# A change to a kernel

A Trainium2 kernel in raw Bass. Each change is traced through the code before it is run; then its result is given, and at the end why.

## The inputs

From the reference program:

~~~python
kernel_name = 'mk_vit_tower_d1_tok_img1024_r4_ebd50e'
~~~

The reference program's inputs, by name, type and shape:

~~~text
x: float32 [64, 3, 256, 256]
L0_tok_scharr: float32 [2, 1, 3, 3]
L0_attn_w: float32 [256]
L0_attn_u: float32 [256]
L0_attn_time_mix_k: float32 [1, 1, 256]
L0_attn_time_mix_v: float32 [1, 1, 256]
L0_attn_time_mix_r: float32 [1, 1, 256]
L0_attn_Wk: float32 [256, 256]
L0_attn_Wv: float32 [256, 256]
L0_attn_Wr: float32 [256, 256]
L0_attn_Wo: float32 [256, 256]
L0_ffn_Wg: float32 [8, 256]
L0_ffn_ln_scale: float32 [8, 256]
L0_ffn_ln_bias: float32 [8, 256]
L0_ffn_W1: float32 [8, 256, 64]
L0_ffn_b1: float32 [8, 64]
L0_ffn_W2: float32 [8, 64, 256]
L0_ffn_b2: float32 [8, 256]
~~~

## The kernel

This version passes the check below. Parts that the changes do not touch are left out, as marked.

~~~python
import concourse.bass as bass
from concourse import mybir
from contextlib import ExitStack
F32 = mybir.dt.float32
F32R = mybir.dt.float32r
BF16 = mybir.dt.bfloat16
ALU = mybir.AluOpType
ACT = mybir.ActivationFunctionType
AXIS_X = mybir.AxisListType.X
GRAY_WEIGHTS = (0.2989, 0.587, 0.114)
LN_EPS = 1e-5
NEVER = -1e38
BONUS_CAP = 40.0
MASK_OUT = -float(2 ** 40)
LOAD, GRAY, EDGE, WKV, PROJ, FFN = range(6)
UNROLL = 4
SETUP_PARAMS, SETUP_CONV = 7, 7
SETUP_PROJECTIONS, SETUP_EXPERTS, SETUP_ALL = 11, 22, 25
CLEARED_B2, CLEARED_IDENT, CLEARED_TAPS, CLEARED_MASK = 1, 3, 7, 17
# ... lines 20 to 27 stand in the diff
        return (self.u - stage) % n
    def count(self, stage, per_pair, k, back=0):
        v = self.j * (UNROLL * per_pair) + (per_pair * (self.u - stage - back) + k)
        return min(max(0, v), per_pair * self.pairs) if isinstance(v, int) else v
    def dma_count(self, stage, dmas, n=2, back=0):
        v = self.j * (UNROLL // n * 16 * dmas) + 16 * dmas * ((self.u - stage - back) // n + 1)
        return max(0, v) if isinstance(v, int) else v
def vision_layer(nc, x, scharr, w, u, time_mix_k, time_mix_v, time_mix_r, Wk, Wv, Wr, Wo,
                 Wg, ln_scale, ln_bias, W1, b1, W2, b2, out):
    B, NCOL, T, D = x.shape
    E, _, H = W1.shape
    P = 128
    PAIRS = B // 2
    HALF = T // P
    CH = D // P
    NB = HALF * 2
    NM = E * H // P
# ... lines 45 to 49 left out
    ROW_TILE = 32
# ... lines 51 to 56 left out
    with ExitStack() as ctx:
        def sb(name, shape, dt=F32):
            return ctx.enter_context(nc.sbuf_tensor(name, shape, dt))
        def sem(name):
            return ctx.enter_context(nc.semaphore(name))
# ... lines 62 to 70 left out
        v_sb = sb("v_sb", [P, NB, T])
# ... lines 72 to 74 left out
        num_state = sb("num_state", [P, NB, T + 1])
        fresh = sb("fresh", [P, NB, T + 1])
        decay = sb("decay", [P, NB, T + 1])
        bonus = sb("bonus", [P, NB, T])
# ... lines 79 to 83 left out
        normed2_t = sb("normed2_t", [P, CH, 2, T])
        normed2_hi, normed2_lo = [sb(f"normed2_{n}", [P, CH, 2, T], F32R) for n in ("hi", "lo")]
        route = sb("route", [P, NB, P], BF16)
        route_t = sb("route_t", [P, 2, T], BF16)
        hidden = sb("hidden", [P, NM, 2, T])
        stats = [sb(f"stats{i}", [P, NB, 6]) for i in range(2)]
        moments = [sb(f"moments{i}", [P, NB, 2]) for i in range(2)]
# ... lines 91 to 96 stand in the diff
        ident = sb("ident", [P, P])
        ident_bf = sb("ident_bf", [P, P], BF16)
        taps = sb("taps", [P, 3, ROW_TILE])
        conv_w = sb("conv_w", [P, 2, ROW_TILE])
        params = sb("params", [P, ROWS])
        w_t = [sb(f"w_{n}_t", [P, CH, D]) for n in "kvro"]
        wg_t = sb("wg_t", [P, CH, ROW_TILE])
# ... lines 104 to 112 left out
        cap = sb("cap", [P, 1])
# ... lines 114 to 116 left out
        w_raw = [(gate, bonus)[i // 2][:, 2 * (i % 2):2 * (i % 2) + 2, :] for i in range(4)]
# ... lines 118 to 120 left out
        b2_rest = edge[3][:, 3, :]
        b2_mid = den_state[:, 0, 0:128].bitcast(BF16)
        w1_scaled = resid[0][:, :, :].rearrange("p (a b) d -> p a (b d)", a=CH)
# ... lines 124 to 132 stand in the diff
        planes_in = [sem(f"planes_in{i}") for i in range(2)]
        s_zeros = sem("zeros")
        s_params_in, s_scharr_dj_in, s_borders = sem("params_in"), sem("scharr_dj_in"), sem("borders")
        s_wo_in = sem("wo_in")
        s_w_in, s_wg_in, s_w1_in, s_w2_in = sem("w_in"), sem("wg_in"), sem("w1_in"), sem("w2_in")
        s_b2_in = sem("b2_in")
        s_cleared, s_built = sem("cleared"), sem("built")
        s_dve_setup, s_act_setup, s_pe_setup = sem("dve_setup"), sem("act_setup"), sem("pe_setup")
        blue_in = [sem(f"blue_in{i}") for i in range(2)]
        s_red, s_green, s_turn = sem("red"), sem("green"), sem("turn")
        s_rows_loaded = sem("rows_loaded")
        stored = [sem(f"stored{i}") for i in range(4)]
        s_scaled = sem("scaled")
        s_edge_ps, s_abs, s_edge = sem("edge_ps"), sem("abs"), sem("edge_done")
        s_stats, s_moments, s_log_var, s_rstd = [[sem(f"{n}{i}") for i in range(2)] for n in (
            "stats", "moments", "log_var", "rstd")]
# ... lines 149 to 160 stand in the diff
        s_logits_ps, s_logits_t, s_logits = sem("logits_ps"), sem("logits_t_done"), sem("logits_done")
        s_best, s_hits, s_ranked, s_best_rank, s_route, s_route_ps, s_route_t = [sem(n) for n in (
            "best_done", "hits", "ranked", "best_rank_done", "route", "route_ps", "route_t")]
        s_hidden_ps, s_masked, s_hidden, s_y_ps, s_result = [sem(n) for n in (
            "hidden_ps", "masked", "hidden_done", "y_ps", "result_done")]
        def wait(eng, semaphore, value):
            if not isinstance(value, int) or value > 0:
                eng.wait_ge(semaphore, value)
        def gray_rows(buf, half):
            return gray_dram[buf, :, 1 + half * P:1 + (half + 1) * P, 1:D + 1].rearrange("i p w -> p i w")
        def run_steps(eng, step, setup_before={}):
# ... lines 172 to 186 left out
        def _(sp):
            def load_planes(j, c, buf):
                first = j * (UNROLL * 2) + 2 * c
# ... lines 190 to 194 left out
            def load_blue(j, c, buf):
                for half in range(HALF):
                    first = j * (UNROLL * 2) + 2 * c
# ... lines 198 to 233 left out
            def step(at):
                if at.has(LOAD) and not at.first():
                    wait(sp, s_green, at.count(LOAD, 16 * HALF, 16 * HALF, back=2))
                    load_planes(at.j, at.u, at.buf(LOAD))
                if at.has(LOAD) or at.has(GRAY):
                    wait(sp, s_edge_ps, at.count(LOAD, 4, 4, back=2))
# ... lines 240 to 243 left out
                if at.has(GRAY):
                    b = at.buf(GRAY)
                    wait(sp, s_green, at.count(GRAY, 16 * HALF, 16 * HALF))
                    for i in range(2):
# ... lines 248 to 253 left out
                        for k in range(2):
                            src = bass.AP(gray_dram.tensor, base + k * (ROW_TILE + 1) * PITCH,
                                          [[1, 3], [ROW_TILE * PITCH, TILES], [1, D]])
                            first = 3 * ROW_TILE + 3 * k
                            sp.dma_start(rows_in[first:first + 3, :, i, :], src).then_inc(s_rows_loaded, 16)
                if at.has(FFN):
                    b = at.buf(FFN, 4)
                    for half in range(HALF):
                        wait(sp, s_result, at.count(FFN, 2, half + 1))
                        first = at.j * (UNROLL * 2) + 2 * (at.u - FFN)
# ... lines 264 to 269 left out
        def _(pool):
# ... lines 271 to 314 left out
            def step(at):
# ... lines 316 to 333 left out
        def _(dve):
            own = [0]
            def done(ins):
                own[0] += 1
                ins.then_inc(s_dve_setup, 1)
                dve.wait_ge(s_dve_setup, own[0])
# ... lines 340 to 404 left out
            def edge_sum(half, at):
                if not at.has(EDGE):
                    return
                wait(dve, s_abs, at.count(EDGE, 4, 2 * half + 2))
                hh = edge[at.buf(EDGE, 4)][:, 2 * half:2 * half + 2, :].rearrange("p i w -> p (i w)")
                dve.tensor_tensor(hh, hh, abs_a[:, half, :], ALU.add).then_inc(s_edge, 1)
            def edge_stats(at):
                if not at.has(EDGE):
                    return
                wait(dve, s_edge, at.count(EDGE, 2, 2))
                for b in range(NB):
                    ins = dve.bn_stats(stats[0][:, b, :], edge[at.buf(EDGE, 4)][:, b, :])
                ins.then_inc(s_stats[0], 1)
            def resid_stats(at):
                if not at.has(PROJ):
                    return
                wait(dve, s_resid, at.count(PROJ, 2, 2))
                for b in range(NB):
                    ins = dve.bn_stats(stats[1][:, b, :], resid[at.buf(PROJ, 4)][:, b, :])
                ins.then_inc(s_stats[1], 1)
            def aggregate(i, stage, at):
                if not at.has(stage):
                    return
                for b in range(NB):
                    ins = dve.bn_aggr(moments[i][:, b, :], stats[i][:, b, :])
                ins.then_inc(s_moments[i], 1)
            def edge_shift(at):
                if not at.has(EDGE):
                    return
                wait(dve, s_rstd[0], at.count(EDGE, 1, 1))
                dve.scalar_tensor_tensor(out=neg_shift[:, :], in0=moments[0][:, :, 0], scalar=-1.0,
                                         in1=rstd[0][:, :], op0=ALU.mult, op1=ALU.mult).then_inc(s_shift, 1)
            def step_difference(at):
                if not at.has(EDGE):
                    return
                wait(dve, s_normed_t, at.count(EDGE, 2, 2))
                dve.tensor_tensor(step_diff[:, :, :], normed_t[:, :, 1:T + 1], normed_t[:, :, 0:T],
                                  ALU.subtract).then_inc(s_diff, 1)
            def mix(i, stage, mix_done, at):
# ... lines 444 to 454 left out
            def running_max(ct, at):
# ... lines 456 to 458 left out
                for i in range(2):
                    ins = dve.tensor_tensor_scan(
                        max_state[:, 2 * ct + i, 1:T + 1], neg_exp_w[:, ct:ct + 1].to_broadcast([P, T]),
                        bank[BANK_K[ct]][:, i * T:(i + 1) * T], NEVER, ALU.add, ALU.max)
                ins.then_inc(s_max, 1)
            def gap_of(ct, at):
                if not at.has(WKV):
                    return
                wait(dve, s_max, at.count(WKV, 2, 1 + ct))
                dve.tensor_tensor(gap[:, 2 * ct:2 * ct + 2, :], pair_view(bank[BANK_K[ct]]),
                                  max_state[:, 2 * ct:2 * ct + 2, 0:T], ALU.subtract).then_inc(s_gap, 1)
# ... lines 470 to 489 stand in the diff
                    return
                wait(dve, s_fresh_v, at.count(WKV, 1, 1))
                dve.tensor_tensor_scan(flat(num_state), flat(decay), flat(fresh), 0.0,
                                       ALU.mult, ALU.add).then_inc(s_num_state, 1)
            def bonus_values(at):
# ... lines 495 to 505 stand in the diff
                    return
                wait(dve, s_gate, at.count(WKV, 2, 2))
                wait(dve, s_num, at.count(WKV, 1, 1))
                dve.scalar_tensor_tensor(out=bonus[:, :, :], in0=gate[:, :, :], scalar=1.0, in1=bonus[:, :, :],
                                         op0=ALU.add, op1=ALU.mult).then_inc(s_gated, 1)
            def gated_wkv(at):
                if not at.has(PROJ):
                    return
                wait(dve, s_gated, at.count(PROJ, 1, 1))
                wait(dve, s_recip, at.count(PROJ, 1, 1))
                dve.tensor_tensor(rwkv[:, :, :], bonus[:, :, :], den[:, :, :], ALU.mult).then_inc(s_rwkv, 1)
            def residual(half, at):
# ... lines 518 to 520 left out
                if half == 0:
                    wait(dve, stored[b], at.dma_count(PROJ, HALF, n=4, back=4))
                wait(dve, s_wo_ps, at.count(PROJ, 2, half + 1))
                dve.tensor_tensor(resid[b][:, 2 * half:2 * half + 2, :], pair_view(bank[BANK_WO[half]]),
                                  edge[b][:, 2 * half:2 * half + 2, :], ALU.add).then_inc(s_resid, 1)
            def normalise2(at):
                if not at.has(PROJ):
                    return
                wait(dve, s_rstd[1], at.count(PROJ, 1, 1))
                for b in range(NB):
                    ins = dve.tensor_scalar(normed2[:, b, :], resid[at.buf(PROJ, 4)][:, b, :],
                                            moments[1][:, b, 0:1], rstd[1][:, b:b + 1], ALU.subtract, ALU.mult)
                ins.then_inc(s_normed2, 1)
            def normed2_low(ct, at):
                if not at.has(PROJ):
                    return
                wait(dve, s_normed2_t, at.count(PROJ, 2, ct + 1))
                dve.tensor_tensor(normed2_lo[:, ct, :, :], pair_view(bank[BANK_NORMED2[ct]]),
                                  normed2_hi[:, ct, :, :].bitcast(F32), ALU.subtract).then_inc(s_normed2_lo, 1)
            def best_logit(at):
                if not at.has(PROJ):
                    return
                wait(dve, s_logits, at.count(PROJ, 1, 1))
                dve.tensor_reduce(best[:, :], logits, AXIS_X, ALU.max).then_inc(s_best, 1)
            def best_hits(at):
                if not at.has(FFN):
                    return
                wait(dve, s_best, at.count(FFN, 1, 1))
                dve.tensor_tensor(rank[:, :, :], logits, best[:, :].unsqueeze(2).to_broadcast([P, NB, E]),
                                  ALU.is_equal).then_inc(s_hits, 1)
            def rank_hits(at):
                if not at.has(FFN):
                    return
                wait(dve, s_hits, at.count(FFN, 1, 1))
                dve.tensor_tensor(rank[:, :, :], rank[:, :, :], descending[:, :].unsqueeze(1).to_broadcast([P, NB, E]),
                                  ALU.mult).then_inc(s_ranked, 1)
            def first_hit(at):
                if not at.has(FFN):
                    return
                wait(dve, s_ranked, at.count(FFN, 1, 1))
                dve.tensor_reduce(best_rank[:, :], rank[:, :, :], AXIS_X, ALU.max).then_inc(s_best_rank, 1)
            def route_of(at):
                if not at.has(FFN):
                    return
                wait(dve, s_best_rank, at.count(FFN, 1, 1))
                groups = route[:, :, :].rearrange("p b (g e) -> p b g e", g=4)
                dve.tensor_tensor(groups[:, :, :, 0:E], rank[:, :, :].unsqueeze(2).to_broadcast([P, NB, 4, E]),
                                  best_rank[:, :].unsqueeze(2).unsqueeze(3).to_broadcast([P, NB, 4, E]),
                                  ALU.is_equal).then_inc(s_route, 1)
            def result(half, at):
                if not at.has(FFN):
                    return
                total = resid[at.buf(FFN, 4)][:, 2 * half:2 * half + 2, :]
# ... lines 574 to 617 stand in the diff
            def pair_view(ps):
                return ps[:, :].rearrange("p (i w) -> p i w", i=2)
            run_steps(dve, step, {2: setup_first, 3: setup_output_projection})
        @block.scalar
        def _(act):
# ... lines 623 to 631 stand in the diff
                    return
                wait(act, s_log_den, at.count(PROJ, 1, 1))
                act.activation(den[:, :, :], den[:, :, :], ACT.Exp, scale=-1.0).then_inc(s_recip, 1)
            def absolute(n, at):
                if not at.has(EDGE):
                    return
                half, c = divmod(n, 2)
                total = edge[at.buf(EDGE, 4)][:, 2 * half:2 * half + 2, :].rearrange("p i w -> p (i w)")
                wait(act, s_edge_ps, at.count(EDGE, 4, n + 1))
                act.activation((abs_a[:, half, :], total)[c], bank[BANK_EDGE[n]][:, :], ACT.Abs).then_inc(s_abs, 1)
            def scaled(c, at):
                if not at.has(GRAY):
                    return
                b = at.buf(GRAY)
                if c == 0:
                    wait(act, planes_in[b], at.dma_count(GRAY, 2 * HALF))
                act.activation(planes[b][:, :, c, :], planes[b][:, :, c, :], ACT.Copy,
                               scale=GRAY_WEIGHTS[c] / GRAY_WEIGHTS[2]).then_inc(s_scaled, 1)
            def copy_v(ct, at):
                if not at.has(WKV):
                    return
                wait(act, s_v_ps, at.count(WKV, 2, 1 + ct))
                act.activation(v_sb[:, 2 * ct:2 * ct + 2, :], pair_view(bank[BANK_V[ct]]), ACT.Copy).then_inc(s_v, 1)
            def fresh_arg(at):
                if not at.has(WKV):
# ... lines 657 to 662 stand in the diff
            def decay_arg(at):
                if not at.has(WKV):
# ... lines 665 to 683 stand in the diff
                for ct in range(CH):
                    seg = slice(2 * ct, 2 * ct + 2)
                    ins = act.activation(bonus[:, seg, :], gap[:, seg, :], ACT.Relu,
                                         bias=cap_less_u[:, ct:ct + 1], scale=-1.0)
                ins.then_inc(s_cap_arg, 1)
            def bonus_of(at):
# ... lines 690 to 696 stand in the diff
                wait(act, s_moments[i], at.count(stage, 1, 1))
                act.activation(log_var[i][:, :], moments[i][:, :, 1], ACT.Ln, bias=eps[:, i:i + 1],
                               scale=1.0 if i == 0 else 1.0 + LN_EPS).then_inc(s_log_var[i], 1)
                wait(act, s_log_var[i], at.count(stage, 1, 1))
                act.activation(rstd[i][:, :], log_var[i][:, :], ACT.Exp, scale=-0.5).then_inc(s_rstd[i], 1)
            def copy_route(at):
                if not at.has(FFN):
                    return
                wait(act, s_route_ps, at.count(FFN, 1, 1))
                act.activation(route_t[:, :, :].rearrange("p i t -> p (i t)"), route_ps, ACT.Copy).then_inc(s_route_t, 1)
            def gelu(m, at):
                if not at.has(FFN):
                    return
                if m == 0:
                    wait(act, s_masked, at.count(FFN, 1, 1))
                wait(act, s_hidden_ps, at.count(FFN, 4, m + 1))
                act.activation(hidden[:, m, :, :], pair_view(bank[BANK_HIDDEN[m]]), ACT.Gelu,
                               bias=b1_full[:, m:m + 1]).then_inc(s_hidden, 1)
            def gate_of(ct, at):
                if not at.has(WKV):
                    return
                wait(act, s_r_ps, at.count(WKV, 2, 1 + ct))
                act.activation(gate[:, 2 * ct:2 * ct + 2, :], pair_view(bank[BANK_R[ct]]), ACT.Tanh, scale=0.5
                               ).then_inc(s_gate, 1)
            def normalise(at):
                if not at.has(EDGE):
                    return
                wait(act, s_shift, at.count(EDGE, 1, 1))
                for b in range(NB):
                    ins = act.activation(normed[:, b, :], edge[at.buf(EDGE, 4)][:, b, :], ACT.Identity,
                                         bias=neg_shift[:, b:b + 1], scale=rstd[0][:, b:b + 1])
                ins.then_inc(s_normed, 1)
            def copy_normed2(ct, at):
                if not at.has(PROJ):
                    return
                act.activation(normed2_t[:, ct, :, :], pair_view(bank[BANK_NORMED2[ct]]), ACT.Copy
                               ).then_inc(s_normed2_t, 1)
            def copy_normed2_high(ct, at):
                if not at.has(PROJ):
                    return
                wait(act, s_normed2_ps, at.count(PROJ, 2, ct + 1))
                act.activation(normed2_hi[:, ct, :, :], pair_view(bank[BANK_NORMED2[ct]]), ACT.Copy)
            def copy_normed(ct, at):
                if not at.has(EDGE):
                    return
                wait(act, s_normed_ps, at.count(EDGE, 2, ct + 1))
                act.activation(normed_t[:, 2 * ct:2 * ct + 2, 1:T + 1], pair_view(bank[BANK_NORMED[ct]]),
                               ACT.Copy).then_inc(s_normed_t, 1)
            def copy_logits(at):
                if not at.has(PROJ):
                    return
# ... lines 748 to 787 stand in the diff
            act.wait_ge(s_dve_setup, SETUP_CONV)
            run_steps(act, step, {3: lambda: act.wait_ge(s_dve_setup, SETUP_PROJECTIONS)})
        @block.tensor
        def _(pe):
            def transposed_weights(i):
                for ct in range(CH):
                    for dt in range(CH):
# ... lines 795 to 804 left out
            pe.wait_ge(s_dve_setup, SETUP_CONV)
            def before_projections():
                pe.wait_ge(s_dve_setup, SETUP_PROJECTIONS)
# ... lines 808 to 813 left out
                for m in range(NM):
                    for ct in range(CH):
                        ins = pe.matmul(b1_ps[:, m * E:(m + 1) * E], w1_raw[:, ct, m * P:(m + 1) * P],
                                        params[:, ROW_BIAS + ct:ROW_B1:CH], start=(ct == 0), stop=(ct == CH - 1))
                ins.then_inc(s_pe_setup, 1)
            def before_experts():
                pe.wait_ge(s_w2_in, 16)
                pe.wait_ge(s_cleared, CLEARED_MASK)
            def convolve(n, at):
                if not at.has(EDGE):
# ... lines 824 to 831 stand in the diff
                                    conv_w[0:TAPS, c, :], rows, start=True, stop=True)
                ins.then_inc(s_edge_ps, 1)
            def project(i, ct, ps, ps_done):
                for kt in range(CH):
                    ins = pe.matmul(ps[:, :], w_t[i][:, kt, ct * P:(ct + 1) * P],
                                    mixed[i][:, 2 * kt:2 * kt + 2, :].rearrange("p i t -> p (i t)"),
                                    start=(kt == 0), stop=(kt == CH - 1))
                ins.then_inc(ps_done, 1)
            def project_k(ct, at):
                if not at.has(WKV):
                    return
# ... lines 843 to 875 stand in the diff
                                        rwkv[:, 2 * kt + i, half * P:(half + 1) * P], w_t[3][:, kt, :],
                                        start=(kt == 0), stop=(kt == CH - 1))
                ins.then_inc(s_wo_ps, 1)
# ... lines 879 to 884 stand in the diff
                        col = i * T + half * P
                        ins = pe.transpose(route_ps[:, col:col + P], route[:, 2 * half + i, :], ident_bf[:, :])
                ins.then_inc(s_route_ps, 1)
            def first_layer(m, at):
# ... lines 889 to 912 stand in the diff
                    for half in range(HALF):
                        col = i * T + half * P
                        ins = pe.transpose(ps[:, col:col + P], src[:, 2 * half + i, ct * P:(ct + 1) * P], ident[:, :])
                return ins
            def transpose_normed2(ct, at):
                if not at.has(PROJ):
                    return
# ... lines 920 to 934 stand in the diff
                if not at.has(PROJ):
                    return
                wait(pe, s_normed2_t, at.count(PROJ, 2, 2))
                for kt in range(CH):
                    for half in range(HALF):
                        for i in range(2):
                            q = 2 * half + i
                            ins = pe.matmul(bank[BANK_LOGITS_T][32 * q:32 * (q + 1), 0:P], wg_t[:, kt, :],
                                            normed2_t[:, kt, i, half * P:(half + 1) * P],
                                            start=(kt == 0), stop=(kt == CH - 1))
                ins.then_inc(s_logits_ps, 1)
# ... lines 946 to 960 stand in the diff
                    for m in range(NM):
                        pe.matmul(ps, hidden[:, m, i, rows], w2_sb[:, m, :], start=(m == 0), stop=False)
# ... lines 963 to 996 stand in the diff
_OUTS = [((64, 256, 256), 'float32')]
def kernel(**inputs):
# ... lines 999 to 1015 left out
~~~

## The check

Each version is built for the chip and then run in the instruction-level simulator with its race detector on. The run must end, and the outputs must be finite and agree with the reference within bounds. A version can fail by a data race, a semaphore race, a deadlock, NaN or inf, wrong values, a read of memory that it has not written, or a refusal by the build. The simulator fills memory that was never written with NaN and refuses most reads of bytes that still belong to an earlier tile.

## Change 1, to the kernel above

~~~diff
--- before.py
+++ after.py
@@ -20,8 +20,10 @@
 class Step:
     def __init__(self, j, u, pairs):
         self.j, self.u, self.pairs = j, u, pairs
+    def is_step(self, n):
+        return isinstance(self.j, int) and UNROLL * self.j + self.u == n
     def first(self):
-        return isinstance(self.j, int) and UNROLL * self.j + self.u == 0
+        return self.is_step(0)
     def has(self, stage):
         return not isinstance(self.j, int) or 0 <= UNROLL * self.j + self.u - stage < self.pairs
     def buf(self, stage, n=2):
@@ -91,6 +93,7 @@
         log_var = [sb(f"log_var{i}", [P, NB]) for i in range(2)]
         rstd = [sb(f"rstd{i}", [P, NB]) for i in range(2)]
         neg_shift = sb("neg_shift", [P, NB])
+        tick = sb("tick", [P, 1])
         best = sb("best", [P, NB])
         rank = sb("rank", [P, NB, E])
         best_rank = sb("best_rank", [P, NB])
@@ -124,9 +127,9 @@
         zeros = rows_in[:, :, :, :].rearrange("p t i w -> p (t i w)")[:, 0:8 * PITCH]
         w1_raw = hidden[:, 0:2, :, :].rearrange("p a b c -> p a (b c)")
         bank = [ctx.enter_context(nc.psum_tensor(f"bank{i}", [P, 512], F32)) for i in range(8)]
-        BANK_EDGE, BANK_WO, BANK_K, BANK_V, BANK_R = (3, 5, 1, 2), (0, 1), (7, 1), (4, 1), (3, 2)
-        BANK_HIDDEN, BANK_NORMED2, BANK_Y, BANK_NORMED = (4, 6, 7, 5), (4, 7), (3, 0), (7, 4)
-        BANK_LOGITS_T, BANK_LOGITS, BANK_ROUTE, BANK_W = 6, 4, 5, (4, 6, 7, 0)
+        BANK_EDGE, BANK_WO, BANK_K, BANK_V, BANK_R = (1, 4, 1, 3), (3, 1), (0, 5), (2, 0), (7, 6)
+        BANK_HIDDEN, BANK_NORMED2, BANK_Y, BANK_NORMED = (5, 6, 4, 1), (5, 2), (1, 7), (0, 3)
+        BANK_LOGITS_T, BANK_LOGITS, BANK_ROUTE, BANK_W = 4, 6, 4, (5, 6, 7, 7)
         logits = bank[BANK_LOGITS][:, 0:P].rearrange("p (b e) -> p b e", b=NB)[:, :, 0:E]
         route_ps = bank[BANK_ROUTE][:, 0:256].bitcast(BF16)
         params_ps, wg_ps, b1_ps = bank[0][:, 0:ROWS], bank[6][:, 0:CH * E], bank[6][:, 64:64 + NM * E]
@@ -149,12 +152,12 @@
         s_shift, s_normed, s_normed_ps, s_normed_t = sem("shift"), sem("normed"), sem("normed_ps"), sem("normed_t")
         s_diff, s_mix_k, s_mix_v, s_mix_r = sem("diff"), sem("mix_k"), sem("mix_v"), sem("mix_r")
         s_k_ps, s_v_ps, s_r_ps, s_v, s_gate = sem("k_ps"), sem("v_ps"), sem("r_ps"), sem("v"), sem("gate")
-        s_max, s_gap, s_fresh_arg, s_decay_arg, s_cap_arg, s_fresh, s_bonus = [sem(n) for n in (
-            "max_done", "gap_done", "fresh_arg", "decay_arg", "cap_arg", "fresh_done", "bonus_done")]
+        s_max, s_gap, s_fresh_arg, s_decay_arg, s_cap_arg, s_decay = [sem(n) for n in (
+            "max_done", "gap_done", "fresh_arg", "decay_arg", "cap_arg", "decay_done")]
         s_den_state, s_den, s_fresh_v, s_num_state = [sem(n) for n in (
             "den_state_done", "den_done", "fresh_v_done", "num_state_done")]
-        s_log_den, s_recip, s_bonus_v, s_num, s_gated, s_rwkv = [sem(n) for n in (
-            "log_den", "recip", "bonus_v", "num", "gated", "rwkv_done")]
+        s_log_den, s_recip, s_num, s_gated, s_rwkv = [sem(n) for n in (
+            "log_den", "recip", "num", "gated", "rwkv_done")]
         s_wo_ps, s_resid = sem("wo_ps"), sem("resid_done")
         s_normed2, s_normed2_ps, s_normed2_t = sem("normed2_done"), sem("normed2_ps"), sem("normed2_t_done")
         s_normed2_lo = sem("normed2_lo_done")
@@ -470,20 +473,19 @@
             def den_scan(at):
                 if not at.has(WKV):
                     return
-                wait(dve, s_fresh, at.count(WKV, 1, 1))
+                wait(dve, s_decay, at.count(WKV, 1, 1))
                 dve.tensor_tensor_scan(flat(den_state), flat(decay), flat(fresh), 0.0,
                                        ALU.mult, ALU.add).then_inc(s_den_state, 1)
             def fresh_values(at):
                 if not at.has(WKV):
                     return
                 wait(dve, s_v, at.count(WKV, 2, 2))
-                wait(dve, s_den_state, at.count(WKV, 1, 1))
                 dve.tensor_tensor(fresh[:, :, 1:T + 1], fresh[:, :, 1:T + 1], v_sb[:, :, :],
                                   ALU.mult).then_inc(s_fresh_v, 1)
             def denominator(at):
                 if not at.has(WKV):
                     return
-                wait(dve, s_bonus, at.count(WKV, 1, 1))
+                wait(dve, s_den_state, at.count(WKV, 1, 1))
                 dve.tensor_tensor(den[:, :, :], bonus[:, :, :], den_state[:, :, 0:T], ALU.add).then_inc(s_den, 1)
             def num_scan(at):
                 if not at.has(WKV):
@@ -495,11 +497,11 @@
                 if not at.has(WKV):
                     return
                 wait(dve, s_den, at.count(WKV, 1, 1))
-                dve.tensor_tensor(bonus[:, :, :], bonus[:, :, :], v_sb[:, :, :], ALU.mult).then_inc(s_bonus_v, 1)
+                dve.tensor_tensor(bonus[:, :, :], bonus[:, :, :], v_sb[:, :, :], ALU.mult)
             def numerator(at):
                 if not at.has(WKV):
                     return
-                wait(dve, s_bonus_v, at.count(WKV, 1, 1))
+                wait(dve, s_num_state, at.count(WKV, 1, 1))
                 dve.tensor_tensor(bonus[:, :, :], bonus[:, :, :], num_state[:, :, 0:T], ALU.add).then_inc(s_num, 1)
             def gate_numerator(at):
                 if not at.has(WKV):
@@ -574,44 +576,45 @@
                 wait(dve, s_y_ps, at.count(FFN, 2, half + 1))
                 dve.tensor_tensor(total, pair_view(bank[BANK_Y[half]]), total, ALU.add).then_inc(s_result, 1)
             def step(at):
-                mix(1, WKV, s_mix_v, at)
+                running_max(0, at)
                 best_hits(at)
-                gated_wkv(at)
                 rank_hits(at)
-                running_max(0, at)
                 first_hit(at)
                 gap_of(0, at)
+                gated_wkv(at)
+                route_of(at)
+                edge_sum(0, at)
                 running_max(1, at)
-                route_of(at)
                 gap_of(1, at)
-                residual(0, at)
-                edge_sum(0, at)
-                residual(1, at)
-                resid_stats(at)
-                if at.has(PROJ):
-                    wait(dve, s_stats[1], at.count(PROJ, 1, 1))
                 edge_sum(1, at)
-                aggregate(1, PROJ, at)
                 edge_stats(at)
                 if at.has(EDGE):
                     wait(dve, s_stats[0], at.count(EDGE, 1, 1))
+                residual(0, at)
+                residual(1, at)
+                resid_stats(at)
+                aggregate(0, EDGE, at)
+                if at.has(PROJ):
+                    wait(dve, s_stats[1], at.count(PROJ, 1, 1))
+                    dve.memset(tick[:, :], 0.0)
+                aggregate(1, PROJ, at)
                 mix(2, WKV, s_mix_r, at)
-                aggregate(0, EDGE, at)
+                normalise2(at)
+                edge_shift(at)
                 den_scan(at)
-                normalise2(at)
+                denominator(at)
                 fresh_values(at)
-                edge_shift(at)
-                denominator(at)
+                bonus_values(at)
                 num_scan(at)
+                numerator(at)
+                result(0, at)
+                gate_numerator(at)
+                step_difference(at)
+                mix(0, EDGE, s_mix_k, at)
                 normed2_low(0, at)
                 normed2_low(1, at)
-                bonus_values(at)
-                result(0, at)
-                numerator(at)
-                step_difference(at)
-                gate_numerator(at)
-                mix(0, EDGE, s_mix_k, at)
                 result(1, at)
+                mix(1, EDGE, s_mix_v, at)
                 best_logit(at)
             def flat(t):
                 return t[:, :, :].rearrange("p s t -> p (s t)")
@@ -623,9 +626,9 @@
             act.wait_ge(s_dve_setup, SETUP_PARAMS)
             act.activation(exp_w[:, :], params[:, ROW_W:ROW_W + CH], ACT.Exp).then_inc(s_act_setup, 1)
             def log_denominator(at):
-                if not at.has(PROJ):
-                    return
-                wait(act, s_den, at.count(PROJ, 1, 1))
+                if not at.has(WKV):
+                    return
+                wait(act, s_den, at.count(WKV, 1, 1))
                 act.activation(den[:, :, :], den[:, :, :], ACT.Ln).then_inc(s_log_den, 1)
             def reciprocal(at):
                 if not at.has(PROJ):
@@ -657,6 +660,8 @@
                     return
                 for ct in range(CH):
                     seg = slice(2 * ct, 2 * ct + 2)
+                    if ct == 0:
+                        wait(act, s_gap, at.count(WKV, 2, 2))
                     ins = act.activation(fresh[:, seg, 1:T + 1], gap[:, seg, :], ACT.Relu,
                                          bias=neg_exp_w[:, ct:ct + 1], scale=-1.0)
                 ins.then_inc(s_fresh_arg, 1)
@@ -665,19 +670,18 @@
                     return
                 for ct in range(CH):
                     seg = slice(2 * ct, 2 * ct + 2)
-                    wait(act, s_gap, at.count(WKV, 2, 1 + ct))
                     ins = act.activation(decay[:, seg, 1:T + 1], gap[:, seg, :], ACT.Relu, bias=exp_w[:, ct:ct + 1])
                 ins.then_inc(s_decay_arg, 1)
             def decay_of(at):
                 if not at.has(WKV):
                     return
                 wait(act, s_decay_arg, at.count(WKV, 1, 1))
-                act.activation(decay[:, :, 1:T + 1], decay[:, :, 1:T + 1], ACT.Exp, scale=-1.0)
+                act.activation(decay[:, :, 1:T + 1], decay[:, :, 1:T + 1], ACT.Exp, scale=-1.0).then_inc(s_decay, 1)
             def fresh_of(at):
                 if not at.has(WKV):
                     return
                 wait(act, s_fresh_arg, at.count(WKV, 1, 1))
-                act.activation(fresh[:, :, 1:T + 1], fresh[:, :, 1:T + 1], ACT.Exp, scale=-1.0).then_inc(s_fresh, 1)
+                act.activation(fresh[:, :, 1:T + 1], fresh[:, :, 1:T + 1], ACT.Exp, scale=-1.0)
             def bonus_arg(at):
                 if not at.has(WKV):
                     return
@@ -690,7 +694,7 @@
                 if not at.has(WKV):
                     return
                 wait(act, s_cap_arg, at.count(WKV, 1, 1))
-                act.activation(bonus[:, :, :], bonus[:, :, :], ACT.Exp, bias=cap[:, :], scale=-1.0).then_inc(s_bonus, 1)
+                act.activation(bonus[:, :, :], bonus[:, :, :], ACT.Exp, bias=cap[:, :], scale=-1.0)
             def reciprocal_std(i, stage, at):
                 if not at.has(stage):
                     return
@@ -748,40 +752,42 @@
                 wait(act, s_logits_ps, at.count(PROJ, 1, 1))
                 act.activation(logits_t[:, :], bank[BANK_LOGITS_T][:, 0:P], ACT.Copy).then_inc(s_logits_t, 1)
             def step(at):
-                if at.u == 0:
+                if at.u == 0 and at.first():
+                    act.preload_act_table_set("natural_log_exp_and_others")
+                scaled(0, at)
+                scaled(1, at)
+                absolute(0, at)
+                reciprocal(at)
+                absolute(1, at)
+                absolute(2, at)
+                absolute(3, at)
+                copy_route(at)
+                fresh_arg(at)
+                fresh_of(at)
+                bonus_arg(at)
+                decay_arg(at)
+                bonus_of(at)
+                copy_v(0, at)
+                reciprocal_std(1, PROJ, at)
+                reciprocal_std(0, EDGE, at)
+                decay_of(at)
+                gelu(0, at)
+                gelu(1, at)
+                copy_v(1, at)
+                gelu(2, at)
+                gelu(3, at)
+                gate_of(0, at)
+                gate_of(1, at)
+                copy_normed2_high(0, at)
+                normalise(at)
+                copy_normed2(0, at)
+                copy_normed2_high(1, at)
+                copy_normed(0, at)
+                copy_normed(1, at)
+                copy_normed2(1, at)
+                if at.has(WKV):
                     act.preload_act_table_set("natural_log_exp_and_others")
                 log_denominator(at)
-                reciprocal(at)
-                absolute(0, at)
-                absolute(1, at)
-                absolute(2, at)
-                scaled(0, at)
-                scaled(1, at)
-                copy_v(0, at)
-                decay_arg(at)
-                decay_of(at)
-                absolute(3, at)
-                fresh_arg(at)
-                fresh_of(at)
-                copy_route(at)
-                bonus_arg(at)
-                reciprocal_std(1, PROJ, at)
-                bonus_of(at)
-                copy_v(1, at)
-                reciprocal_std(0, EDGE, at)
-                for m in range(NM):
-                    gelu(m, at)
-                gate_of(0, at)
-                normalise(at)
-                copy_normed2_high(0, at)
-                copy_normed2(0, at)
-                copy_normed2_high(1, at)
-                copy_normed2(1, at)
-                copy_normed(0, at)
-                copy_normed(1, at)
-                gate_of(1, at)
-                if at.has(WKV):
-                    act.preload_act_table_set("natural_log_exp_and_others")
                 copy_logits(at)
             def pair_view(ps):
                 return ps[:, :].rearrange("p (i w) -> p i w", i=2)
@@ -824,8 +830,12 @@
                     return
                 half, c = divmod(n, 2)
                 if n == 0:
+                    wait(pe, s_result, at.count(EDGE, 2, 1, back=4))
                     wait(pe, s_rows_loaded, at.count(EDGE, 16 * X_DMAS, 16 * X_DMAS))
-                    wait(pe, s_result, at.count(EDGE, 2, 1, back=4))
+                elif n == 1:
+                    wait(pe, s_logits_t, at.count(EDGE, 1, 1, back=3))
+                elif n == 2:
+                    wait(pe, s_abs, at.count(EDGE, 4, 1))
                 for q in range(4):
                     rows = rows_in[0:TAPS, 4 * half + q, :, :].rearrange("p i w -> p (i w)")
                     ins = pe.matmul(bank[BANK_EDGE[n]][ROW_TILE * q:ROW_TILE * (q + 1), :],
@@ -843,33 +853,32 @@
                 if ct == 0:
                     wait(pe, s_mix_k, at.count(WKV, 1, 1))
                 else:
-                    wait(pe, s_abs, at.count(WKV, 4, 3, back=-1))
+                    wait(pe, s_normed2_lo, at.count(WKV, 2, 1, back=2))
                 project(0, ct, bank[BANK_K[ct]], s_k_ps)
             def project_v(ct, at):
                 if not at.has(WKV):
                     return
                 if ct == 0:
                     wait(pe, s_mix_v, at.count(WKV, 1, 1))
-                    wait(pe, s_hits, at.count(WKV, 1, 1, back=2))
                 else:
-                    wait(pe, s_gap, at.count(WKV, 2, 2))
-                    wait(pe, s_resid, at.count(WKV, 2, 2, back=1))
+                    wait(pe, s_gap, at.count(WKV, 2, 1))
                 project(1, ct, bank[BANK_V[ct]], s_v_ps)
             def project_r(ct, at):
                 if not at.has(WKV):
                     return
                 if ct == 0:
                     wait(pe, s_mix_r, at.count(WKV, 1, 1))
+                    if at.is_step(WKV):
+                        pe.wait_ge(s_dve_setup, SETUP_ALL)
                 else:
-                    wait(pe, s_abs, at.count(WKV, 4, 4, back=-1))
+                    wait(pe, s_hidden, at.count(WKV, 4, 2, back=2))
                 project(2, ct, bank[BANK_R[ct]], s_r_ps)
             def output_projection(half, at):
                 if not at.has(PROJ):
                     return
                 if half == 0:
+                    wait(pe, s_abs, at.count(PROJ, 4, 4, back=-2))
                     wait(pe, s_rwkv, at.count(PROJ, 1, 1))
-                else:
-                    wait(pe, s_gap, at.count(PROJ, 2, 2, back=-1))
                 for i in range(2):
                     for kt in range(CH):
                         ins = pe.matmul(bank[BANK_WO[half]][:, i * D:(i + 1) * D],
@@ -879,6 +888,7 @@
             def transpose_route(at):
                 if not at.has(FFN):
                     return
+                wait(pe, s_abs, at.count(FFN, 4, 2, back=-3))
                 wait(pe, s_route, at.count(FFN, 1, 1))
                 for i in range(2):
                     for half in range(HALF):
@@ -889,24 +899,25 @@
                 if not at.has(FFN):
                     return
                 if m == 0:
-                    wait(pe, s_v, at.count(FFN, 2, 1, back=-2))
+                    wait(pe, s_gap, at.count(FFN, 2, 2, back=-2))
                     wait(pe, s_normed2_lo, at.count(FFN, 2, 2))
                 for kt in range(CH):
                     for n, (weights, part) in enumerate(((w1_hi, normed2_hi), (w1_lo, normed2_hi), (w1_hi, normed2_lo))):
                         ins = pe.matmul(bank[BANK_HIDDEN[m]][:, :], weights[:, kt, m * P:(m + 1) * P],
                                         part[:, kt, :, :].rearrange("p i t -> p (i t)"),
-                                        start=(kt == 0 and n == 0 and m < NM - 1),
-                                        stop=(kt == CH - 1 and n == 2 and m == NM - 1))
+                                        start=(kt == 0 and n == 0 and m == 0),
+                                        stop=(kt == CH - 1 and n == 2 and m > 0))
                 ins.then_inc(s_hidden_ps, 1)
             def mask_out(at):
                 if not at.has(FFN):
                     return
+                wait(pe, s_resid, at.count(FFN, 2, 2, back=-1))
                 wait(pe, s_route_t, at.count(FFN, 1, 1))
                 for m in range(NM):
                     rows = slice(32 * m, 32 * (m + 1))
                     ins = pe.matmul(bank[BANK_HIDDEN[m]][:, :], mask_rows[rows, m * P:(m + 1) * P],
                                     route_t[rows, :, :].rearrange("p i t -> p (i t)"),
-                                    start=(m == NM - 1), stop=(m < NM - 1))
+                                    start=(m > 0), stop=(m == 0))
                 ins.then_inc(s_masked, 1)
             def transposed(src, ps, ct):
                 for i in range(2):
@@ -920,15 +931,11 @@
                 if ct == 0:
                     wait(pe, s_hidden, at.count(PROJ, 4, 1, back=1))
                     wait(pe, s_normed2, at.count(PROJ, 1, 1))
-                else:
-                    wait(pe, s_hidden, at.count(PROJ, 4, 3, back=1))
                 transposed(normed2, bank[BANK_NORMED2[ct]], ct).then_inc(s_normed2_ps, 1)
             def transpose_normed(ct, at):
                 if not at.has(EDGE):
                     return
                 if ct == 0:
-                    wait(pe, s_normed2_t, at.count(EDGE, 2, 2, back=2))
-                    wait(pe, s_normed2_lo, at.count(EDGE, 2, 2, back=2))
                     wait(pe, s_normed, at.count(EDGE, 1, 1))
                 transposed(normed, bank[BANK_NORMED[ct]], ct).then_inc(s_normed_ps, 1)
             def route_logits(at):
@@ -946,15 +953,15 @@
             def transpose_logits(at):
                 if not at.has(FFN):
                     return
-                wait(pe, s_normed2_lo, at.count(FFN, 2, 1))
                 wait(pe, s_logits_t, at.count(FFN, 1, 1))
                 pe.transpose(bank[BANK_LOGITS][:, 0:P], logits_t[:, :], ident[:, :]).then_inc(s_logits, 1)
             def second_layer(half, at):
                 if not at.has(FFN):
                     return
                 if half == 0:
+                    wait(pe, s_hidden, at.count(FFN, 4, 4))
+                else:
                     wait(pe, s_gate, at.count(FFN, 2, 1, back=-2))
-                    wait(pe, s_hidden, at.count(FFN, 4, 4))
                 for i in range(2):
                     ps = bank[BANK_Y[half]][:, i * D:(i + 1) * D]
                     rows = slice(half * P, (half + 1) * P)
@@ -963,34 +970,33 @@
                     ins = pe.matmul(ps, route_t[:, i, rows], b2_parts[:, :], start=False, stop=True)
                 ins.then_inc(s_y_ps, 1)
             def step(at):
-                transpose_logits(at)
                 convolve(0, at)
                 convolve(1, at)
+                transpose_logits(at)
+                project_k(0, at)
                 convolve(2, at)
-                project_k(0, at)
+                convolve(3, at)
                 project_k(1, at)
                 project_v(0, at)
+                transpose_route(at)
                 output_projection(0, at)
-                transpose_route(at)
-                convolve(3, at)
                 output_projection(1, at)
                 first_layer(0, at)
+                mask_out(at)
                 first_layer(1, at)
+                project_v(1, at)
                 first_layer(2, at)
-                mask_out(at)
-                project_v(1, at)
+                first_layer(3, at)
                 project_r(0, at)
-                first_layer(3, at)
                 project_r(1, at)
                 transpose_normed2(0, at)
                 transpose_normed2(1, at)
                 second_layer(0, at)
                 transpose_normed(0, at)
                 transpose_normed(1, at)
+                second_layer(1, at)
                 route_logits(at)
-                second_layer(1, at)
-            run_steps(pe, step, {3: before_projections, 4: lambda: pe.wait_ge(s_dve_setup, SETUP_ALL),
-                                 5: before_experts})
+            run_steps(pe, step, {3: before_projections, 5: before_experts})
 _INS = ['x', 'L0_tok_scharr', 'L0_attn_w', 'L0_attn_u', 'L0_attn_time_mix_k', 'L0_attn_time_mix_v',
         'L0_attn_time_mix_r', 'L0_attn_Wk', 'L0_attn_Wv', 'L0_attn_Wr', 'L0_attn_Wo', 'L0_ffn_Wg',
         'L0_ffn_ln_scale', 'L0_ffn_ln_bias', 'L0_ffn_W1', 'L0_ffn_b1', 'L0_ffn_W2', 'L0_ffn_b2']
~~~

### Trace

1. The hunks in order.
 - `is_step` is added; `first` now goes through it.
 - `tick` [P, 1] is added, and the bank tables for EDGE, WO, K, V, R, HIDDEN, NORMED2, Y, NORMED, LOGITS_T, LOGITS, ROUTE and W change.
 - `s_fresh`, `s_bonus` and `s_bonus_v` go; `s_decay` comes.
 - DVE: `den_scan`, `denominator`, `fresh_values`, `bonus_values` and `numerator` change waits; the step is reordered; `mix(1)` moves from WKV to EDGE; a memset of `tick` is added.
 - ACT: `log_denominator` moves to WKV; `fresh_arg` and `decay_arg` change waits; `s_decay` is raised in `decay_of`; the step and the table preloads move.
 - PE: the waits of most helpers change, the hidden groups' start/stop flags change, the step is reordered, and the step-4 SETUP_ALL wait moves into `project_r(0)`.

2. PE order in step s, with banks: conv0 1, conv1 4, logits 6, K0 0, conv2 1, conv3 3, K1 5, V0 2, route 4, WO0 3, WO1 1, FL0 5, mask 5/6/4/1, FL1 6, V1 0, FL2 4, FL3 1, R0 7, R1 6, N2_0 5, N2_1 2, Y0 1, N0 0, N1 3, Y1 7, logits_t 4. Pairs: EDGE s-2, WKV s-3, PROJ s-4, FFN s-5.

3. Bank 1.
 - conv0 follows Y0 of step s-1 (pair s-6). `wait(pe, s_result, at.count(EDGE, 2, 1, back=4))` gives 2(s-6)+1, the read by `result(0)`.
 - At s=5 the value clamps to 0. Is WO1 of step 4 still being read? N2_0 of step 4 waited on `s_normed2`, which lies behind `residual(1)`; closed.
 - conv2 waits for `s_abs` 1, the read of conv0.
 - WO1 follows WO0's `count(PROJ, 4, 4, back=-2)`, all four absolutes.
 - The mask waits `s_resid` 2 of pair s-4, and Y0 waits `s_hidden` 4.
 - In tail steps without conv0, WO1 follows `s_rwkv`; `gated_wkv` of step s is behind `result(0)` of s-1 on DVE.

4. Bank 4. conv1 waits `s_logits_t` of pair s-5, copied in step s-1. The route transpose waits `s_abs` 2 of pair s-2. The mask waits `s_route_t`. logits_t waits `s_normed2_t` 2, and `copy_normed2(1)` is behind `gelu(2)` on ACT. The Trainium skill's page on PSUM calls the ScalarE and VectorE queues strict FIFO, so these chains hold.

5. Banks 0 and 3.
 - V1 waits `s_gap` 1, the last reader of K0.
 - N0 waits `s_normed`, raised by `normalise` after `copy_v(1)` on ACT.
 - The next K0 waits `s_mix_k`, behind `step_difference`, which waits `s_normed_t` 2. That also releases bank 3 for conv3, which follows K0 on PE.
 - WO0 waits the four absolutes. N1 follows N2_0's wait on `s_normed2`, behind `residual(0)`.

6. Banks 5 and 2.
 - K1 waits `s_normed2_lo` at 2(s-5)+1: `normed2_low(0)` of step s-1, itself after both ACT reads of that bank.
 - FL0 waits `s_gap` 2 of pair s-3. N2_0 waits `s_hidden` 1.
 - At step 4, with no FL0, N2_0's `s_normed2` lies behind `gap_of(1)`.
 - V0 waits `s_mix_v`, now made at the end of step s-1 after `normed2_low(1)`.
 - N2_1 lost its own wait. Can it overtake `copy_v(0)`? `normalise2` waits `s_rstd[1]`, and `reciprocal_std(1)` is issued after `copy_v(0)`; closed.

7. Banks 6 and 7.
 - The logits transpose waits `s_logits_t`; `copy_logits` is last on ACT, after `gate_of(1)` and the gelus.
 - The mask into 6 follows `s_route_t`, hence `best_hits`.
 - R1 waits `s_hidden` at 4(s-5)+2, `gelu(1)`.
 - R0 waits `s_mix_r`; `mix(2)` follows `result(1)` of s-1 on DVE. Y1 waits `s_gate` 1 of pair s-3.
 - In the last step Y1 follows `s_route_t`, also behind the preceding `result(1)`.

8. Setup banks. BANK_W puts r and o both in 7. At step 3 `before_projections` waits SETUP_PROJECTIONS first; the lines placing `transposed_weights(3)` and the copies counted to 11 are left out. R0 and R1 are the first step users of 7 and 6, and `if at.is_step(WKV): pe.wait_ge(s_dve_setup, SETUP_ALL)` fires at j=0, u=3. DVE setup for step 3 precedes DVE step 3, so this wait needs nothing from later PE work. EDGE at step 2 uses only 0, 1, 3 and 4, clear of 5, 6 and 7.

9. Accumulation flags. Bank 5: FL0 starts at m=0, kt=0, n=0, and mask m=0 has start False, stop True. Banks 6, 4, 1: the mask starts, then FL1 to FL3 add with start False and stop at the end. No other group enters these banks between (V1 is in 0). Each row tile of the mask has its own bank. `gelu(0)` waits `s_masked` as well as `s_hidden_ps`; closed.

10. WKV data. ACT runs `fresh_of`, `bonus_of`, then `decay_of`, which raises `s_decay`; `den_scan` waits it, so fresh, decay and bonus are ready. `denominator` waits `s_den_state`. `fresh_values` overwrites fresh after that wait, so the scan has read it. `bonus_values` waits `s_den`. Does `numerator` see the product in bonus without `s_bonus_v`? `num_scan` stands between, and `numerator` waits `s_num_state`. The skill's VectorE page warns that DRAIN alone is no fence, but names one intervening op or a semaphore as removing the stale read; both are here.

11. ACT overwrites.
 - `fresh_arg` waits `s_gap` 2; `gap_of(1)` is behind `gated_wkv`, so `bonus_arg` cannot destroy bonus early.
 - gap is rewritten by DVE in the next step, after `den_scan` waited `s_decay`, which is behind all three gap readers.
 - v_sb: V0 of the next step waits `s_mix_v`, after `bonus_values`.
 - gate: `gate_of(0)` needs R0 and `s_mix_r`, after the previous `gate_numerator`.
 - den: Ln ends step s, `reciprocal` runs in s+1, `gated_wkv` waits `s_recip`, then `denominator` overwrites on DVE.

12. `mix(1)` early. mixed[1] of pair s-2 is written at step s after `fresh_values` waited `s_v` 2, so V1 of pair s-3 has read it. `mix(2)` still reads normed_t in step s: N0 follows R0, which waits `s_mix_r`, so `copy_normed` comes later. mix's inner waits are left out.

13. Deadlock walk of a middle step.
 - conv0, conv1, logits and K0 need only step s-1. conv2 needs abs(0); ACT reaches it after `reciprocal`, whose Ln was in s-1.
 - DVE reaches gap0, gated and route; `transpose_route` follows, then `copy_route`.
 - WO feeds residuals, moments and `mix(2)`; `fresh_arg` needs gap1, and the stds need moments. The mask needs `s_resid` and `s_route_t`, both available.
 - The gelus need FL1 to FL3, which need no later ACT work. N2 needs `normalise2`; N0 needs `edge_shift`; `result(0)` needs Y0 after the gelus; `normed2_low` needs ACT copies after N1.
 - `best_logit` at the DVE end waits the next PE step's transpose, which needs `result(0)`, loaded rows and `copy_logits`, all earlier. No cycle.

14. Smaller items. `tick` is an fp32 DVE memset in SBUF, legal and never read. `aggregate(0)` and `aggregate(1)` both follow waits on their stats. The table preload only moves; the skill says the compiler back end places a load before activations that need one.

15. Every bank reuse closes through a printed wait or FIFO chain, first steps and tail included. The riskiest new access is R0 and R1 into banks 7 and 6 at step 3, closed by the SETUP_ALL wait in `project_r`; sharing bank 7 between weight transposes rests partly on lines left out. The forecast is a pass.

Verdict before the run: it passes the check (chance of passing: 84 in 100).

### Result

The version passed the check. It also gave the right result on a Trainium2 chip.

## Why change 1 passed

A near version failed with a data race:

~~~text
RaceCondition: Single-core race (core 0)
READ(num_state) without proper synchronization with prior op WRITE(num_state) which is DVE instruction #76, but this READ is only synchronized with DVE instructions through #75.
Prior Instruction I-921 : DVE TensorScalarPtr wait:S[fresh_v_done]>=1 out=[dt.float32@num_state_set:[[1028, 128], [1, 1028]]] in=[dt.float32@decay_set:[[1028, 128], [1, 1028]], 0, dt.float32@fresh_set:[[1028, 128], [1, 1028]]] op0=AluOpType.mult reverse0=False op1=AluOpType.add reverse1=False apply_transpose=False is_tensor_scalar_addr=False is_scalar_tensor_tensor=True is_tensor_tensor_scan=True negate_second_output=False  update:S[num_state_done]++1
[cut]
~~~

From that version to this one:

~~~diff
--- before.py
+++ after.py
@@ -157,6 +157,6 @@
         s_den_state, s_den, s_fresh_v, s_num_state = [sem(n) for n in (
             "den_state_done", "den_done", "fresh_v_done", "num_state_done")]
-        s_log_den, s_recip, s_bonus_v, s_num, s_gated, s_rwkv = [sem(n) for n in (
-            "log_den", "recip", "bonus_v", "num", "gated", "rwkv_done")]
+        s_log_den, s_recip, s_num, s_gated, s_rwkv = [sem(n) for n in (
+            "log_den", "recip", "num", "gated", "rwkv_done")]
         s_wo_ps, s_resid = sem("wo_ps"), sem("resid_done")
         s_normed2, s_normed2_ps, s_normed2_t = sem("normed2_done"), sem("normed2_ps"), sem("normed2_t_done")
@@ -498,9 +498,9 @@
                     return
                 wait(dve, s_den, at.count(WKV, 1, 1))
-                dve.tensor_tensor(bonus[:, :, :], bonus[:, :, :], v_sb[:, :, :], ALU.mult).then_inc(s_bonus_v, 1)
+                dve.tensor_tensor(bonus[:, :, :], bonus[:, :, :], v_sb[:, :, :], ALU.mult)
             def numerator(at):
                 if not at.has(WKV):
                     return
-                wait(dve, s_bonus_v, at.count(WKV, 1, 1))
+                wait(dve, s_num_state, at.count(WKV, 1, 1))
                 dve.tensor_tensor(bonus[:, :, :], bonus[:, :, :], num_state[:, :, 0:T], ALU.add).then_inc(s_num, 1)
             def gate_numerator(at):
~~~

The most fragile place is the DVE run `bonus_values`, `num_scan`, `numerator`. The change puts the last two next to each other, and `numerator` reads `num_state[:, :, 0:T]`, which the scan has just written. The line that keeps it right is `wait(dve, s_num_state, at.count(WKV, 1, 1))`: the scan itself raises that semaphore.

The near version waited on `s_bonus_v`, raised by `bonus_values`, the instruction before the scan. The message says just this: the scan is DVE instruction #76, and the read is "only synchronized with DVE instructions through #75". Its printed part names the read of `num_state` but not the reader; `numerator` is the only printed reader of `num_state`, and its wait is the only wait that the repair changes. In the kernel before the change `num_scan` was issued before `bonus_values`, so there the wait on `s_bonus_v` lay behind the scan.

Dropping the increment on `bonus_values` is sound because the scan comes after it: a wait on the later DVE instruction covers both inputs. The rule comes from the Trainium skill's VectorE page, where the DRAIN does not make a same-engine read-after-write safe, and the message enforces it. Whether the near version would read stale values on a chip was not run.

The trace in hindsight. The forecast was right. Step 10 decided it, and its line `numerator` waits `s_num_state` is the one that matters. It put the question only about the product in `bonus`; the hazard the near run shows is on `num_state`. Its "both are here" holds for `bonus`; for `num_state` there is no intervening op, only the semaphore.

Step 14 is false in "The table preload only moves": the first preload also changes its condition, from `if at.u == 0:` to `if at.u == 0 and at.first():`. Step 13 is false in saying that ACT reaches abs(0) after `reciprocal`: the new ACT step has `absolute(0, at)` before `reciprocal(at)`, so conv2 does not depend on `reciprocal`, and the conclusion of no cycle stands. Step 1 is false in listing `bonus_values` among the helpers whose waits change: it keeps its wait on `s_den` and loses only its increment.

Steps 8 and 12 rested partly on left-out lines: the copies between the two weight transposes in bank 7, and the waits inside `mix`. The pass settles both for the simulator, and the chip run gave the right result.

To carry over. When a reorder puts a DVE read directly behind the DVE instruction that writes its operand, with no explicit drain between them, check for every input that the awaited semaphore is raised by the last of its writers, by a later compute instruction on that queue, or behind a wait for one of these, not by an earlier one.
